# A change to a kernel

A Trainium2 kernel in raw Bass. Each change is traced through the code before it is run; then its result is given, and at the end why.

## The inputs

The reference program's inputs, by name, type and shape:

~~~text
x: float32 [8, 2048, 64]
adj: int32 [2048, 2048]
L0_gnn_W_w: float32 [64, 64]
L0_gnn_W_b: float32 [64]
L0_gnn_a: float32 [128, 2048]
L1_gnn_Wh: float32 [4, 64, 64]
L1_gnn_bh: float32 [4, 64]
L1_gnn_Wo: float32 [64, 256]
L1_gnn_bo: float32 [64]
L1_gnn_gamma: float32 [64]
L1_gnn_beta: float32 [64]
~~~

## The kernel

This version passes the check below. Parts that the changes do not touch are left out, as marked.

~~~python
from contextlib import ExitStack, contextmanager
import concourse.bass as bass
from concourse import mybir
ALU = mybir.AluOpType
ACT = mybir.ActivationFunctionType
AX = mybir.AxisListType
F32 = mybir.dt.float32
F16 = mybir.dt.float16
BF16 = mybir.dt.bfloat16
I32 = mybir.dt.int32
U32 = mybir.dt.uint32
P = 128
B, N, D = 8, 2048, 64
H = 4
NT = N // P
BD = B * D
BANK = 512
SCALE = 32768.0
MASKED_SCORE = 1e16
EPS = 1e-5
LAYER1 = B * H
INSTANCES = LAYER1 + B
OPERAND_DMAS = 4
G = 4
UNITS = B * NT // G
FINISH_STEPS = 42
FLUSH = 5
LOG_SCALE = 10.397207708399179
HALF = NT // 2 * D
def build(nc, x, adj, w0, b0, a, wh, bh, wo, bo, gamma, beta, out):
    ctx = ExitStack()
    with ctx:
        def sb(name, shape, dt):
            return ctx.enter_context(nc.sbuf_tensor(name, shape, dt))
        def dram(name, shape, dt):
            return nc.dram_tensor(name, shape, dt, kind="Internal").ap()
        made = {}
        def sem(name):
            if name not in made:
                made[name] = ctx.enter_context(nc.semaphore(name))
            return made[name]
        hT_d = dram("hT_d", [INSTANCES * P, N], F16)
        h_d = dram("h_d", [P, INSTANCES, NT * P], F16)
        z_d = dram("z_d", [P, LAYER1, NT * D], F32)
# ... lines 45 to 58 left out
        operands = sb("operands", [P, 3, 2, N], F16)
        hi_lo = operands[:, 0]
        lo_hi = operands[:, 1]
        bias = operands[:, 2].rearrange("p u n -> p (u n)").bitcast(F32).rearrange("p (i d) -> p i d", d=D)
        v_parts = sb("v_parts", [P, 2, NT * P], F16)
# ... lines 64 to 68 left out
        outs = sb("outs", [P, 2, NT * D], F32)
# ... lines 70 to 92 left out
        ps = ctx.enter_context(nc.psum_tensor("ps", [P, 8, BANK], F32))
        block = ctx.enter_context(nc.Block())
        def pair(ap):
            return ap.rearrange("p (b c) -> p b c", c=D)
        def attention(first, last, eng, step, peeled=2):
            def apart(instance, parity, tiles, fresh):
                for t in tiles:
                    def tile(lag, t=t):
                        if t >= lag:
                            return parity, t - lag
                        return None if fresh else (1 - parity, NT + t - lag)
                    step((instance - LAYER1) * NT + t, t % 2, instance, t, parity, tile)
            def head(instance, parity, fresh=False):
                apart(instance, parity, range(2), fresh)
            def body(instance, parity, fresh=False):
                apart(instance, parity, range(2, peeled), fresh)
                with strided(eng, peeled, NT, 2) as t:
                    for u in range(2):
                        step((instance - LAYER1) * NT + t + u, u, instance, t + u, parity, lambda lag: (parity, t + u - lag))
# ... lines 112 to 121 left out
        def unrolled(eng, step):
            def run(i, p, fresh=False):
                for t in range(NT):
                    def back(lag, t=t):
                        if t >= lag:
                            return i, p, t - lag
                        return None if fresh else (i - 1, 1 - p, NT + t - lag)
                    step(i * NT + t, i, t, p, back)
            run(0, 0, True)
            run(1, 1)
            run(2, 0)
            with nc.Fori(0, LAYER1 // 2 - 2, engines=(eng.engine,), hint_back_edge=True) as r:
                run(r * 2 + 3, 1)
                run(r * 2 + 4, 0)
            run(LAYER1 - 1, 1)
            for t in range(NT, NT + FLUSH):
                step((LAYER1 - 1) * NT + t, LAYER1, t, 0, lambda lag: (LAYER1 - 1, 1, t - lag) if t - lag < NT else None)
        @contextmanager
        def strided(eng, first, end, by):
            with eng.Fori(first // by, end // by) as i:
                yield i * by
        def col(ap, i, w=1):
            return ap[:, i * w:(i + 1) * w] if isinstance(i, int) else ap[:, bass.ts(i, w)]
        def gate(eng, name):
            eng.sem_inc(sem(f"{name}_gate"), 1)
        def since(eng, s, n):
            if not (isinstance(n, int) and n <= 0):
                eng.wait_ge(s, n)
        def stage16(buffer, u, at, n):
            return buffer[:, u, at // 2:(at + n) // 2].bitcast(F16)
        def x_parts(u):
            return stage16(scores, u, 0, G * P).rearrange("p (s k c) -> p s k c", s=G, k=2)
        def xT_parts(u):
            return stage16(scores, u, G * P, G * P)
        def z_in(w):
            return (outs[:, 0, :], mask_slot[:, 0, :].bitcast(F32), mask_slot[:, 1, :].bitcast(F32), outs[:, 1, :])[w]
        def z_parts(w):
            return stage16(scores, w // 2, w % 2 * H * G * P, H * G * P)
        def z_split(w, part):
            return z_parts(w).rearrange("p (c k d) -> p c k d", k=2, d=D)[:, :, part, :]
        def z_columns(w):
            return z_in(w).rearrange("p (c d) -> p c d", d=D)
        def zT_parts(u):
            return stage16(probs, u, 0, H * G * P)
        def h2_parts(u):
            return probsT_hi[:, u, 0, :]
        def h2_part(u, part):
            return h2_parts(u).rearrange("p (s k d) -> p s k d", s=G, k=2)[:, :, part, :]
        def h2T_parts(u):
            return probsT_hi[:, u, 1, :]
        def quads(eng, step):
            for w in range(4):
                step(w, w, 0)
            with nc.Fori(1, B - 1, engines=(eng.engine,), hint_back_edge=True) as b:
                for w in range(4):
                    step(b * 4 + w, w, b)
            for w in range(4):
                step((B - 1) * 4 + w, w, B - 1)
        def h_parts(u):
            return stage16(probs, u, 0, H * G * P)
        def hT_parts(u):
            return stage16(probs, u, H * G * P, H * G * P)
        def banks16(bank, n):
            return ps[:, bank:bank + n, :].rearrange("p a n -> p (a n)").bitcast(F16)
        def outs_free(eng, instance):
            since(eng, sem("outs_taken"), instance - LAYER1 - 1)
        def units(eng, step):
            step(0, 0)
            step(1, 1)
            with strided(eng, 2, UNITS - 2, 2) as k:
                for u in range(2):
                    step(k + u, u)
            step(UNITS - 2, 0)
            step(UNITS - 1, 1)
        def within(k):
            return not isinstance(k, int) or 0 <= k < UNITS
        ones16 = operands[:, 2, 1, 0:P]
        TURN_BANK = (4, 5, 6, 5)
        def high_bank(half):
            return ps[:, 4 + half, :].bitcast(BF16)
        def turns(g, u):
            return (g - u) * 8 + 16
        def out_slot(tt):
            return ps[:, 6 + tt // 4 % 2, tt % 4 * D:(tt % 4 + 1) * D]
        def products(u):
            return ps[:, 2 + 2 * u:4 + 2 * u, :].rearrange("p a n -> p (a n)").rearrange("p (s h d) -> p s h d", s=G, h=H)
        def by_tiles(parts, part):
            return parts.rearrange("p (h s k d) -> p s h k d", h=H, s=G, k=2)[:, :, :, part, :]
        def stores(k, u):
            return (k - u) * 8
        def half_x1(c):
            return col(xs, c, HALF)
        def half_out(b, half):
            return out[b].rearrange("(p t) c -> p (t c)", t=NT)[:, half * HALF:(half + 1) * HALF]
        def finish(eng, c, u, half, name):
            last = name == "last"
            n = 1 if last else c + 1
            x1 = half_x1(c)
            y = outs[:, u, half * HALF:(half + 1) * HALF]
            inverses = row_inv[:, u, half * (NT // 2):(half + 1) * (NT // 2)]
            squares = scratch[:, 0:HALF]
            def grid(ap):
                return ap.rearrange("p (t c) -> p t c", c=D)
            def over_features(ap):
                return ap.rearrange("p (t o) -> p t o", o=1).to_broadcast([P, NT // 2, D])
            def row(k):
                return rows[:, k:k + 1, :].to_broadcast([P, NT // 2, D])
            steps = []
            def then(instruction):
                steps.append(1)
                instruction.then_inc(sem(f"{name}_step"), 1)
                eng.wait_ge(sem(f"{name}_step"), len(steps) if last else c * FINISH_STEPS + len(steps))
                gate(eng, name)
            def signal(what, instruction, n):
                instruction.then_inc(sem(f"{name}_{what}"), 1)
                eng.wait_ge(sem(f"{name}_{what}"), n)
                gate(eng, name)
            def total(v, k):
                if last:
                    then(eng.tensor_reduce(stats[:, k, :], grid(v), AX.X, ALU.add))
                    return
                w, v, s = D // 2, grid(v), grid(squares)
                while w:
                    o = s[:, :, 0:w] if w > 1 else stats[:, k, :].rearrange("p (t o) -> p t o", o=1)
                    then(eng.tensor_tensor(o, v[:, :, 0:w], v[:, :, w:2 * w], ALU.add))
                    v, w = s, w // 2
            def centred(v, k):
                total(v, 0)
                then(eng.tensor_scalar(stats[:, 0, :], stats[:, 0, :], -1.0 / D, 0.0, ALU.mult, ALU.add))
                then(eng.tensor_tensor(grid(v), grid(v), over_features(stats[:, 0, :]), ALU.add))
                then(eng.tensor_tensor(squares, v, v, ALU.mult))
                total(squares, 1)
                var = eng.tensor_scalar(stats[:, 1, :], stats[:, 1, :], 1.0 / D, EPS, ALU.mult, ALU.add)
                if last:
                    signal("var", var, k + 1)
                    eng.wait_ge(sem("last_rstd"), k + 1)
                else:
                    then(var)
                    then(eng.tensor_tensor(stats[:, 2, :], stats[:, 1, :], half_neg[:, 0:NT // 2], ALU.pow))
            then(eng.tensor_tensor(grid(y), grid(y), over_features(inverses), ALU.mult))
            then(eng.tensor_tensor(grid(y), grid(y), row(1), ALU.add))
            then(eng.tensor_scalar(squares, y, 0.0, -0.8, ALU.min, ALU.mult))
            then(eng.tensor_tensor(y, y, squares, ALU.add))
            centred(y, 0)
            then(eng.tensor_tensor(grid(y), grid(y), over_features(stats[:, 2, :]), ALU.mult))
            then(eng.tensor_tensor(grid(y), grid(y), row(2), ALU.mult))
            then(eng.tensor_tensor(grid(y), grid(y), row(3), ALU.add))
            then(eng.tensor_tensor(x1, x1, y, ALU.add))
            if half == 1 and not last:
                eng.sem_inc(sem("outs_taken"), 1)
            centred(x1, 1)
            signal("done", eng.tensor_tensor(grid(x1), grid(x1), over_features(stats[:, 2, :]), ALU.mult), n)
            assert last or len(steps) == FINISH_STEPS
        @block.sync
        def _(sp):
            for b in range(B):
                sp.dma_start(xs[:, b * NT * D:(b + 1) * NT * D],
                             x[b].rearrange("(p t) c -> p (t c)", t=NT)).then_inc(sem("x_loaded"), 16)
            sp.dma_start(w_nat[0:D, 0:D], w0).then_inc(sem("weights_loaded"), 16)
            sp.dma_start(w_nat[:, D:3 * D].rearrange("p (k c) -> p k c", k=2),
                         wh.rearrange("(k h) d c -> (h d) k c", k=2)).then_inc(sem("weights_loaded"), 16)
            sp.dma_start(w_nat[0:D, 3 * D:7 * D], wo).then_inc(sem("weights_loaded"), 16)
            sp.dma_start(bh_rows[:, :, :].rearrange("p h d -> p (h d)"),
                         bh.rearrange("h d -> (h d)").rearrange("(o n) -> o n", o=1).to_broadcast([P, H * D])).then_inc(sem("weights_loaded"), 16)
            sp.dma_start(a_in, a).then_inc(sem("weights_loaded"), 16)
            for k, row in enumerate((b0, bo, gamma, beta)):
                sp.dma_start(rows[:, k, :], row.rearrange("(o c) -> o c", o=1).to_broadcast([P, D])).then_inc(sem("weights_loaded"), 16)
            def load_adj(t, u):
                sp.dma_start(adj_slot[:, u, :],
                             adj.rearrange("(p t) m -> p (t m)", t=NT)[:, bass.ts(t, N)]).then_inc(sem(f"adj_loaded{u}"), 16)
            load_adj(0, 0)
            load_adj(1, 1)
            with strided(sp, 2, NT, 2) as t:
                for u in range(2):
                    sp.wait_ge(sem("mask_made"), t + u - 1)
                    load_adj(t + u, u)
            sp.wait_ge(sem("lo_made"), NT)
            sp.wait_ge(sem("shift_cleared"), 1)
            sp.wait_ge(sem("hi_made"), NT)
            for lo, hi in ((0, 112), (112, 127)):
                sp.dma_start(shifted[lo + 1:hi + 1, 0:BD], h_hi[lo:hi, (NT - 1) * BD:NT * BD]).then_inc(sem("shifted_in"), 16)
                sp.dma_start(shifted[lo + 1:hi + 1, BD:2 * BD], h_lo[lo:hi, (NT - 1) * BD:NT * BD]).then_inc(sem("shifted_in"), 16)
            with sp.Fori(0, B) as b:
                for j in range(NT // G):
                    u = j % 2
                    k = b * (NT // G) + j
                    sp.wait_ge(sem("p1_lo"), k + 1)
                    sp.dma_start(h_d[:, bass.ts(b, H), j * G * P:(j + 1) * G * P],
                                 h_parts(u).rearrange("p (h n) -> p h n", h=H)).then_inc(sem(f"h_stored{u}"), 16)
                    sp.wait_ge(sem("p1_hT_a"), k + 1)
                    sp.wait_ge(sem("p1_hT_b"), k + 1)
                    sp.dma_start(hT_d[bass.ts(b, H * P), j * G * P:(j + 1) * G * P].rearrange("(h q) n -> q h n", h=H),
                                 hT_parts(u).rearrange("p (h n) -> p h n", h=H)).then_inc(sem(f"hT_stored{u}"), 16)
            for u in range(2):
                sp.wait_ge(sem(f"h_stored{u}"), 8 * UNITS)
                sp.wait_ge(sem(f"hT_stored{u}"), 8 * UNITS)
            def load_part(i, parity, k):
                s = sem(f"operands{parity}")
                if k == 3:
                    sp.dma_start(v_parts[:, parity, :], h_d[:, i, :] if isinstance(i, int) else h_d[:, bass.ds(i, 1), :]).then_inc(s, 16)
                    return
                to, row, at, rows_ = ((hi_lo, 0, 0, P), (lo_hi, 0, D, D), (lo_hi, D, 0, D))[k]
                at = i * P + at
                sp.dma_start(to[row:row + rows_, parity, :],
                             hT_d[at:at + rows_, :] if isinstance(i, int) else hT_d[bass.ds(at, rows_), :]).then_inc(s, 16)
            for i in range(2):
                for k in range(OPERAND_DMAS):
                    load_part(i, i, k)
            def step(g, u, instance, t, parity, tile):
                if t is None:
                    return
                if not (isinstance(g, int) and g == 0):
                    sp.wait_ge(sem("l2_masked1"), g)
                    gate(sp, "sp")
                sp.dma_start(mask_slot[:, 1 - u, :], col(mask, (t + 1) % NT, N)).then_inc(sem(f"mask_staged{1 - u}"), 16)
                k = t - 2 if isinstance(t, int) else OPERAND_DMAS
                if 0 <= k < OPERAND_DMAS and more(instance):
                    if k == 0:
                        sp.wait_ge(sem("l2_weighed"), (instance - LAYER1) * NT)
                        gate(sp, "sp")
                    load_part(instance + 1, 1 - parity, k)
            def more(instance):
                return not isinstance(instance, int) or instance not in (0, LAYER1 - 1, LAYER1, INSTANCES - 1)
            def store_z(i, p):
                sp.wait_ge(sem("out_copied"), i * 4 + 4)
                gate(sp, "sp")
                sp.dma_start(z_d[:, i, :] if isinstance(i, int) else z_d[:, bass.ds(i, 1), :], outs[:, p, :]).then_inc(sem(f"z_stored{p}"), 16)
            def layer1_step(g, i, t, p, back):
                u = t % 2
                for half in range(2):
                    if back(2):
                        sp.wait_ge(sem(f"low{half}"), g - 1)
                        gate(sp, "sp")
                        if half == 0:
                            since(sp, sem("weighed"), g - 3)
                            gate(sp, "sp")
                        w = slice(half * N // 2, (half + 1) * N // 2)
                        sp.dma_start_transpose(lowT[:, u, w].rearrange("p (c q) -> p c q", q=P), low[:, u, w]).then_inc(sem(f"low_turned{half}{u}"), 16)
                k = t - 3
                if 0 <= k < OPERAND_DMAS and not (isinstance(i, int) and i in (0, LAYER1 - 1, LAYER1)):
                    if k == 0:
                        sp.wait_ge(sem("high_weighed"), i * NT)
                        gate(sp, "sp")
                        sp.wait_ge(sem("weighed"), i * NT)
                        gate(sp, "sp")
                    load_part(i + 1, 1 - p, k)
                if t == 10 and not (isinstance(i, int) and i == 0):
                    store_z(i - 1, 1 - p)
            def load_z(b, w):
                sp.dma_start(z_in(w).rearrange("p (h n) -> p h n", h=H),
                             z_d[:, b * H:(b + 1) * H, w * G * D:(w + 1) * G * D] if isinstance(b, int) else
                             z_d[:, bass.ts(b, H), w * G * D:(w + 1) * G * D]).then_inc(sem(f"z_in{w}"), 16)
            def store_h2(b, w):
                sp.wait_ge(sem("p2_lo"), b * 4 + w + 1)
                gate(sp, "sp")
                sp.dma_start(h_d[:, LAYER1 + b, w * G * P:(w + 1) * G * P] if isinstance(b, int) else
                             h_d[:, bass.ds(b + LAYER1, 1), w * G * P:(w + 1) * G * P],
                             h2_parts(w % 2)).then_inc(sem(f"h2_stored{w % 2}"), 16)
            def store_h2T(b, w):
                sp.wait_ge(sem("p2_hT"), b * 4 + w + 1)
                gate(sp, "sp")
                sp.dma_start(hT_d[(LAYER1 + b) * P:(LAYER1 + b + 1) * P, w * G * P:(w + 1) * G * P] if isinstance(b, int) else
                             hT_d[bass.ts(b + LAYER1, P), w * G * P:(w + 1) * G * P],
                             h2T_parts(w % 2)).then_inc(sem(f"h2T_stored{w % 2}"), 16)
            def p2_step(k, w, b):
                if within(k + 4):
                    sp.wait_ge(sem("p2_zlo"), k + 1)
                    gate(sp, "sp")
                    load_z(b + 1, w)
                if within(k - 3):
                    store_h2T(b if w == 3 else b - 1, (w + 1) % 4)
                if within(k - 2):
                    store_h2(b if w >= 2 else b - 1, (w + 2) % 4)
            unrolled(sp, layer1_step)
            for b in range(4):
                sp.wait_ge(sem(f"z_stored{b % 2}"), 16 * (b // 2 + 1))
            load_z(0, 0)
            store_z(LAYER1 - 1, 1)
            for u in range(2):
                for half in range(2):
                    sp.wait_ge(sem(f"low_turned{half}{u}"), turns(LAYER1 * NT - 2 + u, u))
            load_z(0, 1)
            load_z(0, 2)
            for u in range(2):
                sp.wait_ge(sem(f"z_stored{u}"), 8 * LAYER1)
            load_z(0, 3)
            quads(sp, p2_step)
            for u in range(2):
                sp.wait_ge(sem(f"h2_stored{u}"), 8 * UNITS - 16)
                sp.wait_ge(sem(f"h2T_stored{u}"), 8 * UNITS - 16 * (1 + u))
            for i in range(2):
                for k in range(OPERAND_DMAS):
                    load_part(LAYER1 + i, i, k)
            store_h2T(B - 1, 1)
            store_h2(B - 1, 2)
            store_h2T(B - 1, 2)
            store_h2(B - 1, 3)
            store_h2T(B - 1, 3)
            for u in range(2):
                sp.wait_ge(sem(f"h2_stored{u}"), 8 * UNITS)
                sp.wait_ge(sem(f"h2T_stored{u}"), 8 * UNITS)
            sp.dma_start(mask_slot[:, 0, :], mask[:, 0:N]).then_inc(sem("mask_staged0"), 16)
            attention(LAYER1, INSTANCES, sp, step, 2 + OPERAND_DMAS)
            sp.wait_ge(sem("mask_staged0"), 16 * (B * NT // 2 + 1))
            sp.wait_ge(sem("last_done"), 1)
            sp.dma_start(half_out(B - 1, 1), half_x1(2 * B - 1)).then_inc(sem("last_stored"), 16)
            sp.wait_ge(sem("last_stored"), 16)
        @block.gpsimd
        def _(pool):
            pool.memset(ident[:, :], 0.0).then_inc(sem("pool_const"), 1)
            pool.memset(node_on[:, :], 1.0).then_inc(sem("pool_const"), 1)
            pool.memset(half_neg[:, :], -0.5).then_inc(sem("pool_const"), 1)
            pool.memset(w0T2[:, :], 0.0).then_inc(sem("w0T2_cleared"), 1)
            pool.memset(shifted[0:1, :], 0.0).then_inc(sem("shift_cleared"), 1)
# ... lines 436 to 443 left out
            with strided(pool, 0, NT, 2) as t:
                for u in range(2):
                    pool.wait_ge(sem("xT"), t + u)
                    gate(pool, "pool")
                    pool.tensor_copy(pair(work[:, u, :]), x_btc[:, :, t + u, :]).then_inc(sem("x_staged"), 1)
            with strided(pool, 0, NT, 2) as i:
                for v in range(2):
                    w = slice(v * B, (v + 1) * B)
                    pool.wait_ge(sem("a_var"), i + v + 1)
                    gate(pool, "pool")
                    pool.tensor_tensor(small[:, 3, w], small[:, 2, w], half_neg[:, 0:B], ALU.pow).then_inc(sem("a_rstd"), 1)
            pool.wait_ge(sem("x1_done"), NT)
            def part_step(k, u):
                since(pool, sem("p1_xT"), k - 1)
                gate(pool, "pool")
                x1 = col(xs, k, G * D).rearrange("p (s c) -> p s c", s=G)
                pool.tensor_copy(x_parts(u)[:, :, 0, :], x1).then_inc(sem("x1_hi"), 1)
                pool.wait_ge(sem("x1_hi"), k + 1)
                gate(pool, "pool")
                pool.tensor_tensor(x_parts(u)[:, :, 1, :], x1, x_parts(u)[:, :, 0, :], ALU.subtract).then_inc(sem("x1_lo"), 1)
            pool.tensor_copy(bias.rearrange("p (b h) d -> p b (h d)", h=H),
                             bh_rows[:, :, :].rearrange("p (o h) d -> p o (h d)", o=1).to_broadcast([P, B, H * D])).then_inc(sem("bias_made"), 1)
            units(pool, part_step)
            def layer1_step(g, i, t, p, back):
                u = 1 - t % 2
                if back(1):
                    pool.wait_ge(sem("exp_done"), g)
                    gate(pool, "pool")
                    for half in range(2):
                        if back(3):
                            pool.wait_ge(sem(f"low_turned{half}{u}"), turns(g - 3, u))
                            gate(pool, "pool")
                        w = slice(half * N // 2, (half + 1) * N // 2)
                        pool.tensor_tensor(low[:, u, w], probs[:, u, w], high[:, u, w], ALU.subtract).then_inc(sem(f"low{half}"), 1)
            unrolled(pool, layer1_step)
            def p2_step(k, w, b):
                pool.wait_ge(sem("p2_zhi"), k + 1)
                gate(pool, "pool")
                pool.tensor_tensor(z_split(w, 1), z_columns(w), z_split(w, 0), ALU.subtract).then_inc(sem("p2_zlo"), 1)
            quads(pool, p2_step)
            def half_batch(b, u, half):
                c = 2 * b + half
                pool.wait_ge(sem("l2_out_copied"), b * NT + (half + 1) * (NT // 2))
                pool.wait_ge(sem("l2_inverse"), b * NT + (half + 1) * (NT // 2))
                gate(pool, "pool")
                finish(pool, c, u, half, "f")
                pool.dma_start(half_out(b, half), half_x1(c)).then_inc(sem("out_stored"), 16)
# ... lines 491 to 502 left out
        def _(pe):
# ... lines 504 to 542 left out
                    def products(t, hi, lo, start, stop):
                        for j in range(4):
                            m = mask[:, bass.ds(t * N + (sweep + u) * (4 * P) + j * P, P)]
                            pe.matmul(ps[:, 4 * u + j, :], m, hi, start=start, stop=False)
                            last = pe.matmul(ps[:, 4 * u + j, :], m, lo, start=False, stop=stop)
                        return last
# ... lines 549 to 555 left out
            def turn_x1(k, u):
                since(pe, sem("x1_lo"), k + 1)
                since(pe, sem("p1_xT_copied"), k - 1)
                for s in range(G):
                    last = pe.transpose(banks16(u, 1)[:, s * P:(s + 1) * P],
                                        x_parts(u).rearrange("p s k c -> p s (k c)")[:, s, :], ident_h[:, :])
                last.then_inc(sem("p1_xT"), 1)
            def turn_h(k, u):
                pe.wait_ge(sem("p1_lo"), k + 1)
                since(pe, sem("p1_hT_a"), k)
                since(pe, sem("p1_hT_b"), k)
                for c in range(H * G):
                    last = pe.transpose(banks16(6, 2)[:, c * P:(c + 1) * P], h_parts(u)[:, c * P:(c + 1) * P], ident_h[:, :])
                last.then_inc(sem("p1_hT"), 1)
            def p1_step(k, u):
                pe.wait_ge(sem("p1_xT_copied"), k + 1)
                since(pe, sem("p1_lo"), k - 1)
                for s in range(G):
                    o = ps[:, 2 + 2 * u + s // 2, (s % 2) * H * D:(s % 2 + 1) * H * D]
                    for part in range(2):
                        last = pe.matmul(o, xT_parts(u)[:, s * P:(s + 1) * P], w16[:, 0, part, :], start=(part == 0), stop=(part == 1))
                last.then_inc(sem("p1_h"), 1)
                if within(k + 1):
                    turn_x1(k + 1, 1 - u)
                if within(k - 1):
                    turn_h(k - 1, 1 - u)
# ... lines 582 to 584 left out
            turn_h(UNITS - 1, 1)
            def step(g, u, instance, t, parity, tile):
                def half(c):
                    since(pe, sem(f"l2_masked{c}"), g)
                    for q in range(2):
                        o = ps[:, 2 * c + q, :]
                        w = slice((2 * c + q) * BANK, (2 * c + q + 1) * BANK)
                        k = col(hi_lo[:, parity], t, P)
                        pe.matmul(o, k, hi_lo[:, parity, w], start=True, stop=False)
                        last = pe.matmul(o, k, lo_hi[:, parity, w], start=False, stop=True)
                    last.then_inc(sem(f"l2_scores{c}"), 1)
                new, old = tile(1), tile(2)
                def turn(q, slot):
                    for j in range(4):
                        c = 4 * q + j
                        last = pe.matmul(ps[:, TURN_BANK[q], j * P:(j + 1) * P], probs[:, slot, c * P:(c + 1) * P], ident[:, :],
                                         start=(j == 0), stop=(j == 3), is_transpose=True, skip_group_check=True)
                    last.then_inc(sem(f"l2_turned{q}"), 1)
                def weigh(q, lag):
                    pe.wait_ge(sem(f"l2_part_lo{q}"), g - lag + 1)
                    slot, held = (u - lag) % 2, tile(lag)[0]
                    for j in range(4):
                        c = 4 * q + j
                        w, v, v_tail = slice(j * P, (j + 1) * P), slice(c * P, c * P + D), slice(c * P + D, (c + 1) * P)
                        hi, lo = probsT_hi[:, slot, q, w], probsT_lo[:, slot, q, w]
                        pe.matmul(ps[:, 7, 0:D], hi, v_parts[:, held, v], start=(c == 0), stop=False)
                        pe.matmul(ps[:, 7, 0:D], hi, v_parts[:, held, v_tail], start=False, stop=False)
                        last = pe.matmul(ps[:, 7, 0:D], lo, v_parts[:, held, v], start=False, stop=(c == NT - 1))
                    return last
                if t is not None:
                    if isinstance(t, int) and t == 0:
                        pe.wait_ge(sem(f"operands{parity}"), (instance - parity) * (8 * OPERAND_DMAS) + 16 * OPERAND_DMAS)
                    half(0)
                if old:
                    pe.wait_ge(sem("l2_part_lo1"), g - 1)
                    turn(3, u)
                if t is not None:
                    half(1)
                if new:
                    pe.wait_ge(sem("l2_exp_done"), g)
                    since(pe, sem("l2_part_lo0"), g - 1)
                    turn(0, 1 - u)
                if tile(3):
                    weigh(2, 3)
                    weigh(3, 3).then_inc(sem("l2_weighed"), 1)
                if new:
                    since(pe, sem("l2_part_lo3"), g - 1)
                    turn(1, 1 - u)
                    since(pe, sem("l2_part_lo2"), g - 1)
                    turn(2, 1 - u)
                if old:
                    since(pe, sem("l2_out_copied"), g - 2)
                    weigh(0, 2)
                    weigh(1, 2)
            def layer1_step(g, i, t, p, back):
                u = t % 2
                live = t < NT
                turning = back(2)
                if live and t == 0:
                    pe.wait_ge(sem(f"operands{p}"), (i - p) * (8 * OPERAND_DMAS) + 16 * OPERAND_DMAS)
                if back(4):
                    old, held, tt = back(4)
                    for c in range(NT):
                        if c % 8 == 0:
                            pe.wait_ge(sem(f"low_turned{c // 8}{u}"), turns(g - 4, u))
                        added = pe.matmul(out_slot(tt), lowT[:, u, c * P:(c + 1) * P], v_parts[:, held, c * P:c * P + D],
                                          start=False, stop=(c == NT - 1))
                    added.then_inc(sem("weighed"), 1)
                for half in range(2):
                    if live:
                        since(pe, sem(f"masked{half}"), g)
                        for b in (2 * half, 2 * half + 1):
                            w = slice(b * BANK, (b + 1) * BANK)
                            pe.matmul(ps[:, b, :], hi_lo[:, p, t * P:(t + 1) * P], hi_lo[:, p, w], start=True, stop=False)
                            scored = pe.matmul(ps[:, b, :], hi_lo[:, p, t * P:(t + 1) * P], lo_hi[:, p, w], start=False, stop=True)
                        scored.then_inc(sem(f"scores{half}"), 1)
                    if turning:
                        if half == 0:
                            pe.wait_ge(sem("exp_done"), g - 1)
                        since(pe, sem(f"high_copied{half}"), g - 2)
                        for j in range(8):
                            key = (8 * half + j) * P
                            flipped = pe.transpose(high_bank(half)[:, j * P:(j + 1) * P], high[:, u, key:key + P], ident16[:, :])
                        flipped.then_inc(sem(f"turned{half}"), 1)
                if back(3):
                    old, held, tt = back(3)
                    if tt % 4 == 0:
                        since(pe, sem("out_copied"), old * 4 + tt // 4 - 1)
                    for c in range(NT):
                        if c % 8 == 0:
                            pe.wait_ge(sem(f"high_copied{c // 8}"), g - 2)
                        w = highT[:, 1 - u, c * P:(c + 1) * P]
                        pe.matmul(out_slot(tt), w, v_parts[:, held, c * P:c * P + D], start=(c == 0), stop=False)
                        added = pe.matmul(out_slot(tt), w, v_parts[:, held, c * P + D:(c + 1) * P], start=False, stop=False)
                    added.then_inc(sem("high_weighed"), 1)
            unrolled(pe, layer1_step)
            def turn_z(k, w):
                u = w % 2
                pe.wait_ge(sem("p2_zlo"), k + 1)
                since(pe, sem("p2_zT_a"), k - 1)
                since(pe, sem("p2_zT_b"), k - 1)
                for c in range(H * G):
                    last = pe.transpose(banks16(2 * u, 2)[:, c * P:(c + 1) * P], z_parts(w)[:, c * P:(c + 1) * P], ident_h[:, :])
                last.then_inc(sem("p2_zT"), 1)
            def turn_h2(k, u):
                pe.wait_ge(sem("p2_lo"), k + 1)
                since(pe, sem("p2_hT"), k - 1)
                for s in range(G):
                    last = pe.transpose(banks16(6 + u, 1)[:, s * P:(s + 1) * P], h2_parts(u)[:, s * P:(s + 1) * P], ident_h[:, :])
                last.then_inc(sem("p2_turned"), 1)
# ... lines 695 to 715 left out
        def _(act):
# ... lines 717 to 719 left out
            with strided(act, 0, NT, 2) as t:
                for u in range(2):
# ... lines 722 to 724 left out
                    act.wait_ge(sem("h32"), t + u + 1)
                    act.activation(h_hi[:, bass.ts(t + u, BD)], h32[:, u * BD:(u + 1) * BD], ACT.Copy,
                                   scale=node_on[:, bass.ds(t + u, 1)]).then_inc(sem("hi_made"), 1)
            act.wait_ge(sem("hsum_ready"), 1)
            act.copy(hsum[:, :], ps[:, 4, :]).then_inc(sem("hsum_copied"), 1)
# ... lines 730 to 733 left out
            def copy_xT(k, u):
                act.wait_ge(sem("p1_xT"), k + 1)
                since(act, sem("p1_h"), k - 1)
                act.copy(xT_parts(u), banks16(u, 1)[:, 0:G * P]).then_inc(sem("p1_xT_copied"), 1)
            def copy_hT(k, u):
                act.wait_ge(sem("p1_hT"), k + 1)
                since(act, sem(f"hT_stored{u}"), stores(k, u))
                act.copy(hT_parts(u)[:, 0:2 * G * P], banks16(6, 1)).then_inc(sem("p1_hT_a"), 1)
            def p1_step(k, u):
                act.wait_ge(sem("p1_h"), k + 1)
                since(act, sem("p1_hT"), k - 1)
                since(act, sem(f"h_stored{u}"), stores(k, u))
                act.copy(by_tiles(h_parts(u), 0), products(u)).then_inc(sem("p1_hi"), 1)
                if within(k + 1):
                    copy_xT(k + 1, 1 - u)
                if within(k - 1):
                    copy_hT(k - 1, 1 - u)
            copy_xT(0, 0)
            units(act, p1_step)
            copy_hT(UNITS - 1, 1)
            def step(g, u, instance, t, parity, tile):
                if isinstance(t, int) and t == 2:
                    outs_free(act, instance)
                if tile(1):
                    old, tt = tile(1)
                    act.wait_ge(sem("l2_masked1"), g)
                    since(act, sem("l2_turned3"), g - 2)
                    act.activation(probs[:, 1 - u, :], scores[:, 1 - u, :], ACT.Exp, bias=neg_max[:, 1 - u:2 - u], scale=-1.0,
                                   accum_out=col(row_sum[:, old], tt)).then_inc(sem("l2_exp_done"), 1)
                def head(q, slot, n):
                    act.wait_ge(sem(f"l2_turned{q}"), n)
                    act.activation(probsT_hi[:, slot, q, :], ps[:, TURN_BANK[q], :], ACT.Copy, scale=SCALE).then_inc(sem(f"l2_part_hi{q}"), 1)
                if tile(2):
                    head(3, u, g - 1)
                if tile(1):
                    head(0, 1 - u, g)
                if tile(3):
                    old, tt = tile(3)
                    act.wait_ge(sem("l2_weighed"), g - 2)
                    act.activation(col(outs[:, old], tt, D), ps[:, 7, 0:D], ACT.Copy, scale=1.0 / SCALE).then_inc(sem("l2_out_copied"), 1)
                if tile(1):
                    head(1, 1 - u, g)
                    head(2, 1 - u, g)
            def layer1_step(g, i, t, p, back):
                u = t % 2
                if back(1):
                    old, held, tt = back(1)
                    act.wait_ge(sem("max_shifted"), g)
                    since(act, sem("turned1"), g - 2)
                    since(act, sem("low1"), g - 2)
                    act.activation(probs[:, 1 - u, :], scores[:, 1 - u, :], ACT.Exp, bias=shifted_max[:, 1 - u:2 - u], scale=-1.0,
                                   accum_out=row_sum[:, held, tt:tt + 1]).then_inc(sem("exp_done"), 1)
                if back(2):
                    since(act, sem("high_weighed"), g - 3)
                    act.wait_ge(sem("turned1"), g - 1)
                    act.copy(highT[:, u, N // 2:N], high_bank(1)).then_inc(sem("high_copied1"), 1)
            unrolled(act, layer1_step)
            def copy_zT(k, u):
                act.wait_ge(sem("p2_zT"), k + 1)
                since(act, sem("p2_h"), k - 1)
                act.copy(zT_parts(u)[:, 0:2 * G * P], banks16(2 * u, 1)).then_inc(sem("p2_zT_a"), 1)
            def head_z(k, w):
                act.wait_ge(sem("p2_leaky"), k + 1)
                since(act, sem("p2_zT"), k - 3)
                act.copy(z_split(w, 0), z_columns(w)).then_inc(sem("p2_zhi"), 1)
            def p2_step(k, w, b):
                u = w % 2
                if within(k + 3):
                    head_z(k + 3, (w + 3) % 4)
                act.wait_ge(sem("p2_h"), k + 1)
                since(act, sem("p2_turned"), k - 1)
                since(act, sem(f"h2_stored{u}"), stores(k, u))
                act.copy(h2_part(u, 0), ps[:, 4 + u, 0:G * D].rearrange("p (s d) -> p s d", s=G)).then_inc(sem("p2_hi"), 1)
                if within(k + 1):
                    copy_zT(k + 1, 1 - u)
            for w in range(3):
                head_z(w, w)
            copy_zT(0, 0)
            quads(act, p2_step)
            attention(LAYER1, INSTANCES, act, step, 4)
        @block.vector
        def _(dve):
# ... lines 816 to 832 left out
            with strided(dve, 0, NT, 2) as t:
                for u in range(2):
# ... lines 835 to 838 left out
                    prod = pair(h32[:, 2 * BD:3 * BD])
                    dve.tensor_tensor(prod, hv, aT[:, bass.ds(t + u, 1), 0:D].to_broadcast([P, B, D]), ALU.mult).then_inc(sem("s1_prod"), 1)
                    dve.wait_ge(sem("s1_prod"), t + u + 1)
                    dve.tensor_reduce(s1[:, t + u, :], prod, AX.X, ALU.add).then_inc(sem("s1_made"), 1)
                    dve.wait_ge(sem("s1_made"), t + u + 1)
                    dve.wait_ge(sem("hi_made"), t + u + 1)
                    dve.scalar_tensor_tensor(h_lo[:, bass.ts(t + u, BD)], h32[:, u * BD:(u + 1) * BD], node_on[:, bass.ds(t + u, 1)],
                                             h_hi[:, bass.ts(t + u, BD)], ALU.mult, ALU.subtract).then_inc(sem("lo_made"), 1)
                    dve.wait_ge(sem(f"adj_loaded{u}"), t * 8 + 16)
                    dve.tensor_scalar(mask[:, bass.ts(t + u, N)].rearrange("p (t q) -> p t q", t=NT),
                                      adj_slot[:, u, :].rearrange("p (q t) -> p t q", t=NT), 0.0, None, ALU.is_gt).then_inc(sem("mask_made"), 1)
            dve.wait_ge(sem("hsum_copied"), 1)
            def over(ap):
                return ap.rearrange("p (b o) -> p b o", o=1).to_broadcast([P, B, D])
            with strided(dve, 0, NT, 8) as i0:
                for j in range(0, 8, 2):
# ... lines 855 to 857 left out
                    for v, i, w, sm in both:
                        dve.tensor_tensor(pair(w[:, 0, :]), pair(ps[:, j + v, :]), aT[:, bass.ds(i, 1), D:P].to_broadcast([P, B, D]),
                                          ALU.mult).then_inc(sem("neigh_free"), 1)
                    for v, i, w, sm in both:
# ... lines 862 to 866 left out
                    for v, i, w, sm in both:
                        dve.wait_ge(sem("s_sum"), i + 1)
                        dve.tensor_scalar(sm[:, 1, :], sm[:, 1, :], node_on[:, bass.ds(i, 1)], None, ALU.mult).then_inc(sem("s_made"), 1)
                    for v, i, w, sm in both:
                        dve.wait_ge(sem("s_made"), i + 1)
# ... lines 872 to 901 left out
            def copy_hT(k, u):
                dve.wait_ge(sem("p1_hT"), k + 1)
                since(dve, sem(f"hT_stored{u}"), stores(k, u))
                dve.tensor_copy(hT_parts(u)[:, 2 * G * P:4 * G * P], banks16(7, 1)).then_inc(sem("p1_hT_b"), 1)
            def p1_step(k, u):
                dve.wait_ge(sem("p1_hi"), k + 1)
                dve.tensor_tensor(by_tiles(h_parts(u), 1), products(u), by_tiles(h_parts(u), 0), ALU.subtract).then_inc(sem("p1_lo"), 1)
                if within(k - 1):
                    copy_hT(k - 1, 1 - u)
            units(dve, p1_step)
            copy_hT(UNITS - 1, 1)
            def step(g, u, instance, t, parity, tile):
                def masked(c):
                    dve.wait_ge(sem(f"l2_scores{c}"), g + 1)
                    if c == 1:
                        dve.wait_ge(sem("l2_masked0"), g + 1)
                    w = slice(c * 2 * BANK, (c + 1) * 2 * BANK)
                    if c == 0:
                        dve.wait_ge(sem(f"mask_staged{u}"), (g - u) * 8 + 16)
                        since(dve, sem("l2_exp_done"), g - 1)
                    gate(dve, "dve")
                    start = 3.0e38 if c == 0 else neg_max0[:, u:u + 1]
                    dve.tensor_tensor_reduce(scores[:, u, w], ps[:, 2 * c:2 * c + 2, :].rearrange("p a n -> p (a n)"), mask_slot[:, u, w],
                                             -1.0, start, ALU.add, ALU.min,
                                             (neg_max0 if c == 0 else neg_max)[:, u:u + 1]).then_inc(sem(f"l2_masked{c}"), 1)
                def remainder(q, slot, n):
                    dve.wait_ge(sem(f"l2_part_hi{q}"), n)
                    dve.scalar_tensor_tensor(probsT_lo[:, slot, q, :], ps[:, TURN_BANK[q], :], SCALE, probsT_hi[:, slot, q, :],
                                             ALU.mult, ALU.subtract).then_inc(sem(f"l2_part_lo{q}"), 1)
                if t is not None:
                    masked(0)
                if tile(2):
                    remainder(3, u, g - 1)
                if t is not None:
                    masked(1)
                if tile(1):
                    for q in range(3):
                        remainder(q, 1 - u, g)
                if isinstance(t, int) and t == 1:
                    outs_free(dve, instance)
                if tile(1):
                    new, tt = tile(1)
                    dve.wait_ge(sem("l2_exp_done"), g)
                    dve.reciprocal(col(row_inv[:, new], tt), col(row_sum[:, new], tt)).then_inc(sem("l2_inverse"), 1)
            def layer1_step(g, i, t, p, back):
                u = t % 2
                for c in range(2):
                    if t < NT:
                        dve.wait_ge(sem(f"scores{c}"), g + 1)
                        if c == 0:
                            since(dve, sem("exp_done"), g - 1)
                        else:
                            dve.wait_ge(sem("masked0"), g + 1)
                        gate(dve, "dve")
                        w = slice(c * 2 * BANK, (c + 1) * 2 * BANK)
                        start = 3.0e38 if c == 0 else neg_max0[:, u:u + 1]
                        dve.tensor_tensor_reduce(scores[:, u, w], ps[:, 2 * c:2 * c + 2, :].rearrange("p a n -> p (a n)"),
                                                 mask[:, t * N + c * 2 * BANK:t * N + (c + 1) * 2 * BANK], -1.0, start, ALU.add, ALU.min,
                                                 (neg_max0 if c == 0 else neg_max)[:, u:u + 1]).then_inc(sem(f"masked{c}"), 1)
                if t < NT:
                    dve.wait_ge(sem("masked1"), g + 1)
                    dve.tensor_scalar(shifted_max[:, u:u + 1], neg_max[:, u:u + 1], LOG_SCALE, None, ALU.add).then_inc(sem("max_shifted"), 1)
                if back(2):
                    dve.wait_ge(sem("turned0"), g - 1)
                    since(dve, sem("high_weighed"), g - 3)
                    dve.tensor_copy(highT[:, u, 0:N // 2], high_bank(0)).then_inc(sem("high_copied0"), 1)
                    old, held, tt = back(2)
                    if tt % 4 == 3:
                        dve.wait_ge(sem("exp_done"), g - 1)
                        dve.reciprocal(row_inv[:, held, tt - 3:tt + 1], row_sum[:, held, tt - 3:tt + 1]).then_inc(sem("inverse"), 1)
                if back(4) and back(4)[2] % 4 == 3:
                    old, held, tt = back(4)
                    k = tt // 4
                    dve.wait_ge(sem("weighed"), g - 3)
                    dve.wait_ge(sem("inverse"), old * 4 + k + 1)
                    if k == 0:
                        gate(dve, "dve")
                        since(dve, sem(f"z_stored{held}"), (old - held) * 8)
                    gate(dve, "dve")
                    for tt in range(4 * k, 4 * k + 4):
                        added = dve.scalar_tensor_tensor(outs[:, held, tt * D:(tt + 1) * D], out_slot(tt), row_inv[:, held, tt:tt + 1],
                                                         bias[:, old, :] if isinstance(old, int) else bias[:, bass.ds(old, 1), :].rearrange("p o d -> p (o d)"),
                                                         ALU.mult, ALU.add)
                    added.then_inc(sem("out_copied"), 1)
            dve.wait_ge(sem("mask_ready"), NT)
            dve.wait_ge(sem("bias_made"), 1)
            unrolled(dve, layer1_step)
            def copy_zT(k, u):
                dve.wait_ge(sem("p2_zT"), k + 1)
                since(dve, sem("p2_h"), k - 1)
                dve.tensor_copy(zT_parts(u)[:, 2 * G * P:4 * G * P], banks16(2 * u + 1, 1)).then_inc(sem("p2_zT_b"), 1)
            def copy_h2T(k, u):
                dve.wait_ge(sem("p2_turned"), k + 1)
                since(dve, sem(f"h2T_stored{u}"), stores(k, u))
                dve.tensor_copy(h2T_parts(u), banks16(6 + u, 1)[:, 0:G * P]).then_inc(sem("p2_hT"), 1)
            def leaky_z(k, w):
                dve.wait_ge(sem(f"z_in{w}"), (k - w) * 4 + 16)
                dve.scalar_tensor_tensor(z_in(w), z_in(w), 0.2, z_in(w), ALU.mult, ALU.max).then_inc(sem("p2_leaky"), 1)
            def p2_step(k, w, b):
                u = w % 2
                if within(k + 4):
                    leaky_z(k + 4, w)
                dve.wait_ge(sem("p2_hi"), k + 1)
                dve.tensor_tensor(h2_part(u, 1), ps[:, 4 + u, 0:G * D].rearrange("p (s d) -> p s d", s=G), h2_part(u, 0),
                                  ALU.subtract).then_inc(sem("p2_lo"), 1)
                if within(k + 1):
                    copy_zT(k + 1, 1 - u)
                if within(k - 1):
                    copy_h2T(k - 1, 1 - u)
# ... lines 1011 to 1020 left out
_INS = ['x', 'adj', 'L0_gnn_W_w', 'L0_gnn_W_b', 'L0_gnn_a', 'L1_gnn_Wh', 'L1_gnn_bh', 'L1_gnn_Wo', 'L1_gnn_bo',
        'L1_gnn_gamma', 'L1_gnn_beta']
def kernel(**inputs):
# ... lines 1024 to 1029 left out
    for name in _INS:
        v = _np.ascontiguousarray(inputs[name])
        arrays[f"in_{name}"] = v
        args.append(nc.dram_tensor(f"in_{name}", v.shape, _mybir.dt.from_np(v.dtype), kind="ExternalInput").ap())
    args.append(nc.dram_tensor("out_0", (B, N, D), F32, kind="ExternalOutput").ap())
# ... lines 1035 to 1038 left out
~~~

## The check

Each version is built for the chip and then run in the instruction-level simulator with its race detector on. The run must end, and the outputs must be finite and agree with the reference within bounds. A version can fail by a data race, a semaphore race, a deadlock, NaN or inf, wrong values, a read of memory that it has not written, or a refusal by the build. The simulator fills memory that was never written with NaN and refuses most reads of bytes that still belong to an earlier tile.

## Change 1, to the kernel above

~~~diff
--- before.py
+++ after.py
@@ -272,6 +272,15 @@
             centred(x1, 1)
             signal("done", eng.tensor_tensor(grid(x1), grid(x1), over_features(stats[:, 2, :]), ALU.mult), n)
             assert last or len(steps) == FINISH_STEPS
+        def load_part(eng, i, parity, k):
+            s = sem(f"operands{parity}")
+            if k == 3:
+                eng.dma_start(v_parts[:, parity, :], h_d[:, i, :] if isinstance(i, int) else h_d[:, bass.ds(i, 1), :]).then_inc(s, 16)
+                return
+            to, row, at, rows_ = ((hi_lo, 0, 0, P), (lo_hi, 0, D, D), (lo_hi, D, 0, D))[k]
+            at = i * P + at
+            eng.dma_start(to[row:row + rows_, parity, :],
+                         hT_d[at:at + rows_, :] if isinstance(i, int) else hT_d[bass.ds(at, rows_), :]).then_inc(s, 16)
         @block.sync
         def _(sp):
             for b in range(B):
@@ -315,18 +324,9 @@
             for u in range(2):
                 sp.wait_ge(sem(f"h_stored{u}"), 8 * UNITS)
                 sp.wait_ge(sem(f"hT_stored{u}"), 8 * UNITS)
-            def load_part(i, parity, k):
-                s = sem(f"operands{parity}")
-                if k == 3:
-                    sp.dma_start(v_parts[:, parity, :], h_d[:, i, :] if isinstance(i, int) else h_d[:, bass.ds(i, 1), :]).then_inc(s, 16)
-                    return
-                to, row, at, rows_ = ((hi_lo, 0, 0, P), (lo_hi, 0, D, D), (lo_hi, D, 0, D))[k]
-                at = i * P + at
-                sp.dma_start(to[row:row + rows_, parity, :],
-                             hT_d[at:at + rows_, :] if isinstance(i, int) else hT_d[bass.ds(at, rows_), :]).then_inc(s, 16)
             for i in range(2):
                 for k in range(OPERAND_DMAS):
-                    load_part(i, i, k)
+                    load_part(sp, i, i, k)
             def step(g, u, instance, t, parity, tile):
                 if t is None:
                     return
@@ -339,13 +339,9 @@
                     if k == 0:
                         sp.wait_ge(sem("l2_weighed"), (instance - LAYER1) * NT)
                         gate(sp, "sp")
-                    load_part(instance + 1, 1 - parity, k)
+                    load_part(sp, instance + 1, 1 - parity, k)
             def more(instance):
                 return not isinstance(instance, int) or instance not in (0, LAYER1 - 1, LAYER1, INSTANCES - 1)
-            def store_z(i, p):
-                sp.wait_ge(sem("out_copied"), i * 4 + 4)
-                gate(sp, "sp")
-                sp.dma_start(z_d[:, i, :] if isinstance(i, int) else z_d[:, bass.ds(i, 1), :], outs[:, p, :]).then_inc(sem(f"z_stored{p}"), 16)
             def layer1_step(g, i, t, p, back):
                 u = t % 2
                 for half in range(2):
@@ -357,16 +353,6 @@
                             gate(sp, "sp")
                         w = slice(half * N // 2, (half + 1) * N // 2)
                         sp.dma_start_transpose(lowT[:, u, w].rearrange("p (c q) -> p c q", q=P), low[:, u, w]).then_inc(sem(f"low_turned{half}{u}"), 16)
-                k = t - 3
-                if 0 <= k < OPERAND_DMAS and not (isinstance(i, int) and i in (0, LAYER1 - 1, LAYER1)):
-                    if k == 0:
-                        sp.wait_ge(sem("high_weighed"), i * NT)
-                        gate(sp, "sp")
-                        sp.wait_ge(sem("weighed"), i * NT)
-                        gate(sp, "sp")
-                    load_part(i + 1, 1 - p, k)
-                if t == 10 and not (isinstance(i, int) and i == 0):
-                    store_z(i - 1, 1 - p)
             def load_z(b, w):
                 sp.dma_start(z_in(w).rearrange("p (h n) -> p h n", h=H),
                              z_d[:, b * H:(b + 1) * H, w * G * D:(w + 1) * G * D] if isinstance(b, int) else
@@ -393,10 +379,11 @@
                 if within(k - 2):
                     store_h2(b if w >= 2 else b - 1, (w + 2) % 4)
             unrolled(sp, layer1_step)
-            for b in range(4):
-                sp.wait_ge(sem(f"z_stored{b % 2}"), 16 * (b // 2 + 1))
+            for u in range(2):
+                sp.wait_ge(sem(f"z_stored{u}"), 8 * LAYER1 - 16 * u)
             load_z(0, 0)
-            store_z(LAYER1 - 1, 1)
+            sp.wait_ge(sem("out_copied"), LAYER1 * 4)
+            sp.dma_start(z_d[:, LAYER1 - 1, :], outs[:, 1, :]).then_inc(sem("z_stored1"), 16)
             for u in range(2):
                 for half in range(2):
                     sp.wait_ge(sem(f"low_turned{half}{u}"), turns(LAYER1 * NT - 2 + u, u))
@@ -411,7 +398,7 @@
                 sp.wait_ge(sem(f"h2T_stored{u}"), 8 * UNITS - 16 * (1 + u))
             for i in range(2):
                 for k in range(OPERAND_DMAS):
-                    load_part(LAYER1 + i, i, k)
+                    load_part(sp, LAYER1 + i, i, k)
             store_h2T(B - 1, 1)
             store_h2(B - 1, 2)
             store_h2T(B - 1, 2)
@@ -787,6 +774,19 @@
                     since(act, sem("high_weighed"), g - 3)
                     act.wait_ge(sem("turned1"), g - 1)
                     act.copy(highT[:, u, N // 2:N], high_bank(1)).then_inc(sem("high_copied1"), 1)
+                k = t - 5
+                if 0 <= k < OPERAND_DMAS and not (isinstance(i, int) and i in (0, LAYER1 - 1, LAYER1)):
+                    if k == 0:
+                        act.wait_ge(sem("high_weighed"), i * NT)
+                        gate(act, "act")
+                        act.wait_ge(sem("weighed"), i * NT)
+                        gate(act, "act")
+                    load_part(act, i + 1, 1 - p, k)
+                if t == 10 and not (isinstance(i, int) and i == 0):
+                    act.wait_ge(sem("out_copied"), i * 4)
+                    gate(act, "act")
+                    act.dma_start(z_d[:, i - 1, :] if isinstance(i, int) else z_d[:, bass.ds(i - 1, 1), :],
+                                  outs[:, 1 - p, :]).then_inc(sem(f"z_stored{1 - p}"), 16)
             unrolled(act, layer1_step)
             def copy_zT(k, u):
                 act.wait_ge(sem("p2_zT"), k + 1)
~~~

### Trace

1. Hunks in order.
 - `load_part` moves to builder scope and takes `eng`; it touches `operands`, `v_parts`, `hT_d`, `h_d` and `operands{parity}`.
 - SP's initial loads and the `step` loads pass `sp`.
 - `store_z` is removed.
 - In SP's `layer1_step`, the operand loads (t=3..6) and the z store (t=10) are removed, with their waits on `high_weighed`, `weighed` and `out_copied`.
 - After `unrolled(sp, ...)`, the four z waits become `8 * LAYER1 - 16 * u`, and the last z store is written inline.
 - SP's LAYER1 loads pass `sp`.
 - ACT's `layer1_step` gains operand loads at t=5..8 and the z store at t=10. It also uses a semaphore `act_gate`.

2. Legality and names. ACT now issues plain copies, DRAM to SBUF and SBUF to DRAM, with no cast. The Trainium skill's DMA page gives ACT a hardware descriptor queue for these. Shapes and register expressions (`i * P + at`, `bass.ds(i - 1, 1)`) match the removed ones, and `i` comes from ACT's own `Fori`. `act_gate` is incremented by ACT, and no printed line waits on it. No printed caller of `store_z` or of the old `load_part` signature remains.

3. Which instances are loaded? The guard excludes i in (0, 31, 32). ACT at i=1 loads 2, at i=2 loads 3, and at i=30 loads 31. Instances 0 and 1 come from SP. In the flush i=32 and t=16..20, so k=11..15 and t is never 10, and nothing is issued. The set is complete.

4. Does ACT overwrite operands still in use? At i, parity 1-p holds instance i-1. ACT waits for `high_weighed` and `weighed` at i*16. At i=1 both are 16, so PE has finished the high and low products of tiles 0..15 of instance 0, and its scores came earlier in PE order. At i=17 the value is 272, and at i=30 it is 480. PE matmuls complete in program order by the skill's tensor engine page, so the last `weighed` covers all reads of `v_parts`, `hi_lo` and `lo_hi`. `bias` lies in `operands[:, 2]`, which `load_part` does not write.

5. Does ACT read `h_d` and `hT_d` before they are stored? SP waits `h_stored{u}` and `hT_stored{u}` at `8 * UNITS`, but ACT has no such wait. SP issues instance 0's loads after those waits, PE waits `operands0 >= 64` before its first scores, and ACT's first load waits `weighed >= 16`. The chain SP, DMA, PE, ACT orders the stores before ACT's reads. Phase 2 stores write instances 32 and up, so they are disjoint from these.

6. Can the shared `operands` semaphores mix increments? Instance 2 adds to `operands0` only after PE has met 64; PE next waits (2-0)*32+64 = 128. Instance 3 adds to `operands1` after `weighed >= 32`, after PE met 64 there; the next wait is (3-1)*32+64 = 128. At instance 31 the wait is 30*32+64 = 1024. SP's LAYER1 load raises `operands0` from 1024 to 1088, which is 32*32+64. Before issuing it, SP has met `out_copied >= 128`. DVE's last increment of that follows `weighed >= 512`, hence PE's last operand wait. Each batch is ordered after the previous full count was met.

7. Can the new ACT waits block progress? At t=5, g=16i+5, `weighed = 16i` is made by PE at step 16i+3. That step waits on `turns(16i-1)`, which SP issues at step 16i+1 once Pool's `low` count is 16i. Pool needs `exp_done = 16i`, which ACT makes at step 16i. In the same PE step, both `high_copied` counts must reach g-2 = 16i+1, made by DVE and ACT at step 16i+2. The scores wait for `masked` at 16i+3; DVE's step 16i+2 needs `exp_done` 16i+1, from ACT step 16i+1. All of this precedes ACT's t=5. At t=10, `out_copied = 4i` comes from DVE at t=3 of instance i after `weighed = 16i`. No cycle forms. At i=1 the numbers are 16, 16 and 4.

8. Can the next instance starve? PE's operand wait for i+1 is at t=0 of i+1, and ACT's loads are at t=5..8 of i. ACT's steps up to t=8 need no i+1 scores. This closes.

9. Is the z store safe on ACT? It reads `outs[:, 1 - p]` after `out_copied >= i * 4`, when all four groups of i-1 are written. DVE rewrites that slot for i+1 at t=7 after `z_stored{held} >= (old - held) * 8`. For old=2 this is 16, one store; for old=31 it is 240, fifteen stores. The store of old-2 is issued at t=10 of old-1, ahead of need. The same wait keeps two same-parity stores from being in flight together.

10. The tail. ACT stores z 0..30: sixteen even stores give `z_stored0` = 256 and fifteen odd stores give `z_stored1` = 240. SP waits exactly 256 and 240, so no partial completion can pass. `load_z(0, 0)` overwrites `outs[:, 0]` after z 30's store has finished reading. It reads instances 0..3, already stored. SP then waits `out_copied >= 128` and stores z 31, taking `z_stored1` to 256; the later `8 * LAYER1` wait meets that before `load_z(0, 3)` writes `outs[:, 1]`. SP's increment is issued after its own 240 wait, and after DVE's last one through `out_copied`.

11. Did the removed SP waits protect anything else? The transposes keep `low{half} >= g - 1` and `weighed >= g - 3`. At g=35 the latter is 32, so tile 31, the last user of that `lowT` slot, is done. The `mask_slot` loads still follow `out_copied >= 128` and all the `low_turned` waits. Its placement in memory is left out, but that tail order is unchanged.

12. Two queues now run together: transposes on SP and copies on ACT. The skill's DMA page warns of two transposing streams and says a transpose beside ordinary DMAs needs nothing. Only SP transposes here. ACT's DMAs touch no bytes that ACT's own activations write in this phase, so ACT's in-flight activations need no extra wait.

13. Weighing. `attention` and part of `p2_step`'s surroundings are partly left out, but no changed line rests on them. No fault was found. The riskiest new access is ACT's first load into `v_parts` and `operands` at i=1. It is closed by `act.wait_ge(sem("weighed"), i * NT)`, which orders both PE's old reads and SP's DRAM stores before it. The forecast is a pass.

Verdict before the run: it passes the check (chance of passing: 90 in 100).

### Result

The version passed the check. It also gave the right result on a Trainium2 chip.

## Why change 1 passed

A near version failed with a data race:

~~~text
RaceCondition: Single-core race (core 0)
WRITE(outs) without proper synchronization with prior op READ(outs) that updates z_stored0 to 256, but this WRITE only waited on z_stored0 >= 240. Both are SDMA packets (numbered per (queue, engine) ring, over the whole run, in the order their producers registered them): prior is packets on HWDGE queue of Activation (qActDynamicHW) engines 0,1,2,3,4,5,6,7,8,9,10,11,12,13,14,15 (#150 on engine 0); current is packets on HWDGE queue of SP (qSPDynamicHW) engines 0,1,2,3,4,5,6,7,8,9,10,11,12,13,14,15 (#1133 on engine 0): different DMA queues, and nothing but a waited semaphore orders packets across [cut]
[cut]
~~~

From that version to this one:

~~~diff
--- before.py
+++ after.py
@@ -380,6 +380,6 @@
                     store_h2(b if w >= 2 else b - 1, (w + 2) % 4)
             unrolled(sp, layer1_step)
-            for b in range(4):
-                sp.wait_ge(sem(f"z_stored{b % 2}"), 16 * (b // 2 + 1))
+            for u in range(2):
+                sp.wait_ge(sem(f"z_stored{u}"), 8 * LAYER1 - 16 * u)
             load_z(0, 0)
             sp.wait_ge(sem("out_copied"), LAYER1 * 4)
~~~

The place most easily broken is the reuse of `outs[:, 0]`. ACT now stores z of instance 30 from that slot at i=31, t=10, and SP later overwrites it with `load_z(0, 0)`. `sp.wait_ge(sem(f"z_stored{u}"), 8 * LAYER1 - 16 * u)` keeps it right. Sixteen even stores raise `z_stored0` to 256, and fifteen odd stores by ACT raise `z_stored1` to 240, so each wait needs every store ACT has issued.

The near version asked only for 16 and 32 on each semaphore. Those values cover the z_d data of instances 0 to 3, not the last reads of `outs`. Its message names a WRITE(outs) on SP's queue against a READ(outs) on ACT's queue that raises `z_stored0` to 256, with only 240 waited. The 240 is likely inherited through DVE's wait for instance 30, `(old - held) * 8`.

In the kernel before the change the small waits sufficed: `store_z` and `load_z` both went out on SP's queue. The queue order there likely protected the slot. The deciding rule is in the message: across DMA queues only a waited semaphore orders packets. The Trainium skill's DMA page agrees that the completion semaphore is the ordering an author has. The near version on a chip: not run.

The trace in hindsight. The forecast was right. Step 10 decided it: it counted 256 and 240, and noted that `load_z(0, 0)` overwrites `outs[:, 0]` only after z 30's store has finished reading. That is the pair the near version raced on. Step 13 ranked the operand load at i=1 as riskiest, while the near version's run broke at the slot of step 10. The pass settles, for the simulator, the cycle doubt of step 7 and the shared-semaphore doubt of step 6; the chip run gave the right result beside SP's transposes, the doubt of step 12. Step 11 set aside the left-out placement of `mask_slot`, and no step's close was a guess.

To carry over. When some DMAs move to another issuing queue, list each buffer they read or write that the old queue touches later, and check that the later DMA is ordered after a wait for the full semaphore count of the last moved one.
